# Rescheduled causal-attention phase: longer lag between softmax, transposes and value products, reordered query tiles, moved projections and layer norms

A Trainium2 kernel in raw Bass, reviewed for correctness before it was run.

## The reference

~~~python
import numpy as np
import jax
import jax.numpy as jnp
def _softmax(x, axis=-1):
    return jax.nn.softmax(x, axis=axis)
def _gelu(x):
    return jax.nn.gelu(x, approximate=True)
def _silu(x):
    return jax.nn.silu(x)
def _sigmoid(x):
    return jax.nn.sigmoid(x)
def _layernorm(x, axis=-1, eps=1e-05):
    m = jnp.mean(x, axis=axis, keepdims=True)
    v = jnp.var(x, axis=axis, keepdims=True)
    return (x - m) / jnp.sqrt(v + eps)
def _scatter_add(tgt, idx, src, axis=0):
    return tgt.at[idx].add(src)
def _segment_sum(src, seg, n):
    return jax.ops.segment_sum(src, seg, n)
kernel_name = 'mk_seq_preln_d1_jaxref_r8_59a183'
def setup_inputs(seed: int=0):
    np.random.seed(seed)
    _w = jnp.asarray
    def _L0_attn_setup():
        import jax, jax.numpy as jnp
        import numpy as np
        B, S, E, H, D = (4, 256, 128, 16, 64)
        def _large_negative_number(dtype):
            return jnp.asarray(-0.7 * jnp.finfo(dtype).max, dtype=dtype)
        key = jax.random.key(seed)
        k1, k2, k3 = jax.random.split(key, 3)
        x = jax.random.normal(k1, (B, S, E), dtype=jnp.float32)
        qkv_w = jax.random.normal(k2, (E, H, 3 * D), dtype=jnp.float32) * (1.0 / np.sqrt(E))
        qkv_b = jnp.zeros((H, 3 * D), dtype=jnp.float32)
        out_w = jax.random.normal(k3, (H, D, E), dtype=jnp.float32) * (1.0 / np.sqrt(H * D))
        out_b = jnp.zeros((E,), dtype=jnp.float32)
        return {'x': x, 'qkv_w': qkv_w, 'qkv_b': qkv_b, 'out_w': out_w, 'out_b': out_b}
    _L0_attn_in = _L0_attn_setup()
    def _L0_ffn_setup():
        import jax, jax.numpy as jnp
        import numpy as np
        DIM = 128
        DEPTH = 6
        HEADS = 16
        DIM_HEAD = 64
        WINDOW = 32
        INNER = HEADS * DIM_HEAD
        DIM_INNER = int(DIM * 4 * 2 / 3)
        QK_SCALE = 8.0
        def shift_tokens(t):
            a, s = jnp.split(t, 2, -1)
            s = jnp.pad(s, ((0, 0), (1, 0), (0, 0)))[:, :-1]
            return jnp.concatenate([a, s], -1)
        def l2norm(t):
            return t / jnp.maximum(jnp.linalg.norm(t, axis=-1, keepdims=True), 1e-12)
        def rotate_half(x):
            x1, x2 = jnp.split(x, 2, -1)
            return jnp.concatenate([-x2, x1], -1)
        def rotary_tables(n):
            half = jnp.arange(0, DIM_HEAD, 2, dtype=jnp.float32)
            inv_freq = 1.0 / 10000.0 ** (half / DIM_HEAD)
            t = jnp.arange(n, dtype=jnp.float32)
            freqs = t[:, None] * inv_freq[None, :]
            freqs = jnp.concatenate([freqs, freqs], -1)
            base_scale = (half + 0.4 * DIM_HEAD) / (1.4 * DIM_HEAD)
            power = (t - n // 2) / (WINDOW // 2)
            scale = base_scale[None, :] ** power[:, None]
            scale = jnp.concatenate([scale, scale], -1)
            return (freqs, scale)
        def local_attention(q, k, v):
            b, h, n, d = q.shape
            w = WINDOW
            nw = n // w
            bq = q.reshape(b, h, nw, w, d)
            bk = k.reshape(b, h, nw, w, d)
            bv = v.reshape(b, h, nw, w, d)
            def look(t):
                p = jnp.pad(t, ((0, 0), (0, 0), (1, 0), (0, 0), (0, 0)))
                return jnp.concatenate([p[:, :, :nw], p[:, :, 1:]], axis=3)
            bk2, bv2 = (look(bk), look(bv))
            seq = jnp.arange(n).reshape(nw, w)
            seq_p = jnp.pad(seq, ((1, 0), (0, 0)), constant_values=-1)
            jt = jnp.concatenate([seq_p[:nw], seq_p[1:]], axis=1)
            it = seq[:, :, None]
            jb = jt[:, None, :]
            mask = (it < jb) | (it > jb + w) | (jb == -1)
            sim = jnp.einsum('bhwie,bhwje->bhwij', bq, bk2) * QK_SCALE
            sim = jnp.where(mask, -jnp.finfo(sim.dtype).max, sim)
            attn = jax.nn.softmax(sim, -1)
            out = jnp.einsum('bhwij,bhwje->bhwie', attn, bv2)
            return out.reshape(b, h, n, d)
        def attn_layer(x, Wqkv, qs, ksc, Wo):
            b, n, _ = x.shape
            qkv = x @ Wqkv
            q, k, v = jnp.split(qkv, 3, -1)
            sh = lambda t: t.reshape(b, n, HEADS, DIM_HEAD).transpose(0, 2, 1, 3)
            q, k, v = (sh(q), sh(k), sh(v))
            q = l2norm(q) * qs
            k = l2norm(k) * ksc
            freqs, scale = rotary_tables(n)
            cos, sin = (jnp.cos(freqs), jnp.sin(freqs))
            q = q * cos * scale + rotate_half(q) * sin * scale
            inv = 1.0 / scale
            k = k * cos * inv + rotate_half(k) * sin * inv
            out = local_attention(q, k, v)
            out = out.transpose(0, 2, 1, 3).reshape(b, n, INNER)
            return out @ Wo
        def ffn_layer(x, g, bln, W1, b1, W2, b2):
            mu = x.mean(-1, keepdims=True)
            var = ((x - mu) ** 2).mean(-1, keepdims=True)
            xn = (x - mu) / jnp.sqrt(var + 1e-05) * g + bln
            hg = xn @ W1 + b1
            a, gate = jnp.split(hg, 2, -1)
            return a * jax.nn.gelu(gate, approximate=False) @ W2 + b2
        key = jax.random.key(seed)
        ks = jax.random.split(key, 8)
        B, N = (2, 256)
        init = lambda k, shape: jax.random.normal(k, shape, jnp.float32) * 0.02
        return {'x': jax.random.normal(ks[0], (B, N, DIM), jnp.float32), 'Wqkv': init(ks[1], (DEPTH, DIM, 3 * INNER)), 'q_scale': jnp.ones((DEPTH, DIM_HEAD), jnp.float32), 'k_scale': jnp.ones((DEPTH, DIM_HEAD), jnp.float32), 'Wo': init(ks[2], (DEPTH, INNER, DIM)), 'ln_g': jnp.ones((DEPTH, DIM), jnp.float32), 'ln_b': jnp.zeros((DEPTH, DIM), jnp.float32), 'W1': init(ks[3], (DEPTH, DIM, 2 * DIM_INNER)), 'b1': jnp.zeros((DEPTH, 2 * DIM_INNER), jnp.float32), 'W2': init(ks[4], (DEPTH, DIM_INNER, DIM)), 'b2': jnp.zeros((DEPTH, DIM), jnp.float32)}
    _L0_ffn_in = _L0_ffn_setup()
    _d = {'L0_attn_x': _L0_attn_in['x'], 'L0_attn_qkv_w': _L0_attn_in['qkv_w'], 'L0_attn_qkv_b': _L0_attn_in['qkv_b'], 'L0_attn_out_w': _L0_attn_in['out_w'], 'L0_attn_out_b': _L0_attn_in['out_b'], 'L0_ffn_Wqkv': _L0_ffn_in['Wqkv'], 'L0_ffn_q_scale': _L0_ffn_in['q_scale'], 'L0_ffn_k_scale': _L0_ffn_in['k_scale'], 'L0_ffn_Wo': _L0_ffn_in['Wo'], 'L0_ffn_ln_g': _L0_ffn_in['ln_g'], 'L0_ffn_ln_b': _L0_ffn_in['ln_b'], 'L0_ffn_W1': _L0_ffn_in['W1'], 'L0_ffn_b1': _L0_ffn_in['b1'], 'L0_ffn_W2': _L0_ffn_in['W2'], 'L0_ffn_b2': _L0_ffn_in['b2']}
    _x0 = _d['L0_attn_x']
    _d['L0_attn_x'] = jax.random.normal(jax.random.fold_in(jax.random.key(seed), 1), (8, 512, 128), dtype=_x0.dtype)
    del _x0
    return _d
def reference(L0_attn_x, L0_attn_qkv_w, L0_attn_qkv_b, L0_attn_out_w, L0_attn_out_b, L0_ffn_Wqkv, L0_ffn_q_scale, L0_ffn_k_scale, L0_ffn_Wo, L0_ffn_ln_g, L0_ffn_ln_b, L0_ffn_W1, L0_ffn_b1, L0_ffn_W2, L0_ffn_b2):
    def _L0_attn_ref(x, qkv_w, qkv_b, out_w, out_b):
        import jax, jax.numpy as jnp
        import numpy as np
        B, S, E, H, D = (4, 256, 128, 16, 64)
        def _large_negative_number(dtype):
            return jnp.asarray(-0.7 * jnp.finfo(dtype).max, dtype=dtype)
        qkv = jnp.einsum('bse,ehd->bshd', x, qkv_w) + qkv_b
        q, k, v = jnp.split(qkv, 3, axis=-1)
        logits = jnp.einsum('bqhd,bkhd->bhqk', q, k)
        logits = logits / jnp.sqrt(jnp.asarray(q.shape[-1], logits.dtype))
        mask = jnp.tril(jnp.ones((q.shape[1], q.shape[1]), dtype=jnp.bool_))
        logits = jnp.where(mask, logits, _large_negative_number(logits.dtype))
        probs = jax.nn.softmax(logits, axis=-1)
        attn = jnp.einsum('bhqk,bkhd->bqhd', probs, v)
        return jnp.einsum('bqhd,hde->bqe', attn, out_w) + out_b
    def _L0_ffn_ref(x, Wqkv, q_scale, k_scale, Wo, ln_g, ln_b, W1, b1, W2, b2):
        import jax, jax.numpy as jnp
        import numpy as np
        DIM = 128
        DEPTH = 6
        HEADS = 16
        DIM_HEAD = 64
        WINDOW = 32
        INNER = HEADS * DIM_HEAD
        DIM_INNER = int(DIM * 4 * 2 / 3)
        QK_SCALE = 8.0
        def shift_tokens(t):
            a, s = jnp.split(t, 2, -1)
            s = jnp.pad(s, ((0, 0), (1, 0), (0, 0)))[:, :-1]
            return jnp.concatenate([a, s], -1)
        def l2norm(t):
            return t / jnp.maximum(jnp.linalg.norm(t, axis=-1, keepdims=True), 1e-12)
        def rotate_half(x):
            x1, x2 = jnp.split(x, 2, -1)
            return jnp.concatenate([-x2, x1], -1)
        def rotary_tables(n):
            half = jnp.arange(0, DIM_HEAD, 2, dtype=jnp.float32)
            inv_freq = 1.0 / 10000.0 ** (half / DIM_HEAD)
            t = jnp.arange(n, dtype=jnp.float32)
            freqs = t[:, None] * inv_freq[None, :]
            freqs = jnp.concatenate([freqs, freqs], -1)
            base_scale = (half + 0.4 * DIM_HEAD) / (1.4 * DIM_HEAD)
            power = (t - n // 2) / (WINDOW // 2)
            scale = base_scale[None, :] ** power[:, None]
            scale = jnp.concatenate([scale, scale], -1)
            return (freqs, scale)
        def local_attention(q, k, v):
            b, h, n, d = q.shape
            w = WINDOW
            nw = n // w
            bq = q.reshape(b, h, nw, w, d)
            bk = k.reshape(b, h, nw, w, d)
            bv = v.reshape(b, h, nw, w, d)
            def look(t):
                p = jnp.pad(t, ((0, 0), (0, 0), (1, 0), (0, 0), (0, 0)))
                return jnp.concatenate([p[:, :, :nw], p[:, :, 1:]], axis=3)
            bk2, bv2 = (look(bk), look(bv))
            seq = jnp.arange(n).reshape(nw, w)
            seq_p = jnp.pad(seq, ((1, 0), (0, 0)), constant_values=-1)
            jt = jnp.concatenate([seq_p[:nw], seq_p[1:]], axis=1)
            it = seq[:, :, None]
            jb = jt[:, None, :]
            mask = (it < jb) | (it > jb + w) | (jb == -1)
            sim = jnp.einsum('bhwie,bhwje->bhwij', bq, bk2) * QK_SCALE
            sim = jnp.where(mask, -jnp.finfo(sim.dtype).max, sim)
            attn = jax.nn.softmax(sim, -1)
            out = jnp.einsum('bhwij,bhwje->bhwie', attn, bv2)
            return out.reshape(b, h, n, d)
        def attn_layer(x, Wqkv, qs, ksc, Wo):
            b, n, _ = x.shape
            qkv = x @ Wqkv
            q, k, v = jnp.split(qkv, 3, -1)
            sh = lambda t: t.reshape(b, n, HEADS, DIM_HEAD).transpose(0, 2, 1, 3)
            q, k, v = (sh(q), sh(k), sh(v))
            q = l2norm(q) * qs
            k = l2norm(k) * ksc
            freqs, scale = rotary_tables(n)
            cos, sin = (jnp.cos(freqs), jnp.sin(freqs))
            q = q * cos * scale + rotate_half(q) * sin * scale
            inv = 1.0 / scale
            k = k * cos * inv + rotate_half(k) * sin * inv
            out = local_attention(q, k, v)
            out = out.transpose(0, 2, 1, 3).reshape(b, n, INNER)
            return out @ Wo
        def ffn_layer(x, g, bln, W1, b1, W2, b2):
            mu = x.mean(-1, keepdims=True)
            var = ((x - mu) ** 2).mean(-1, keepdims=True)
            xn = (x - mu) / jnp.sqrt(var + 1e-05) * g + bln
            hg = xn @ W1 + b1
            a, gate = jnp.split(hg, 2, -1)
            return a * jax.nn.gelu(gate, approximate=False) @ W2 + b2
        for i in range(DEPTH):
            x = attn_layer(shift_tokens(x), Wqkv[i], q_scale[i], k_scale[i], Wo[i]) + x
            x = ffn_layer(shift_tokens(x), ln_g[i], ln_b[i], W1[i], b1[i], W2[i], b2[i]) + x
        return x
    x = L0_attn_x
    x = x + _L0_attn_ref(_layernorm(x, axis=-1), L0_attn_qkv_w, L0_attn_qkv_b, L0_attn_out_w, L0_attn_out_b)
    x = x + _L0_ffn_ref(_layernorm(x, axis=-1), L0_ffn_Wqkv, L0_ffn_q_scale, L0_ffn_k_scale, L0_ffn_Wo, L0_ffn_ln_g, L0_ffn_ln_b, L0_ffn_W1, L0_ffn_b1, L0_ffn_W2, L0_ffn_b2)
    return x
_drawn_inputs = setup_inputs
def setup_inputs(seed=0):
    import zlib
    import numpy as np
    out = dict(_drawn_inputs(seed))
    spreads = {'L0_attn_qkv_b': (0.0, 0.1),
     'L0_attn_out_b': (0.0, 0.1),
     'L0_ffn_q_scale': (1.0, 0.6),
     'L0_ffn_k_scale': (1.0, 0.6),
     'L0_ffn_ln_g': (1.0, 0.6),
     'L0_ffn_ln_b': (0.0, 0.8),
     'L0_ffn_b1': (0.0, 0.8),
     'L0_ffn_b2': (0.0, 0.1)}
    factors = {'L0_ffn_W1': 3.671, 'L0_ffn_W2': 3.612}
    for name, (base, spread) in spreads.items():
        noise = np.random.default_rng([zlib.crc32(name.encode()), seed]).standard_normal(out[name].shape)
        drawn = base * np.exp(spread * noise) if base else spread * noise
        out[name] = jnp.asarray(drawn.astype(out[name].dtype))
    for name, factor in factors.items():
        out[name] = (out[name] * factor).astype(out[name].dtype)
    return out
~~~

## The kernel before

This version passed the check below.

Parts that the change does not touch are left out, as marked.

~~~python
from contextlib import ExitStack
import numpy as np
import concourse.bass as bass
from concourse import mybir
ALU = mybir.AluOpType
ACT = mybir.ActivationFunctionType
AX_X = mybir.AxisListType.X
F32 = mybir.dt.float32
BF16 = mybir.dt.bfloat16
P = 128
BATCH, SEQ, E = 8, 512, 128
HEADS, D = 16, 64
INNER = HEADS * D
PAIRS = HEADS // 2
QTILES = SEQ // P
DEPTH = 6
WINDOW = 32
DIM_INNER = int(E * 4 * 2 / 3)
HCH = -(-DIM_INNER // P)
HROWS = [min(P, DIM_INNER - P * i) for i in range(HCH)]
QK_SCALE = 8.0
EPS = 1e-5
MASKED = -1e30
LN2 = float(np.log(2.0))
NORM_FLOOR = 1e-24
NORM_LIFT = 2.0 ** 20
KT_STEP = P - WINDOW
KTILES = (SEQ - P) // KT_STEP + 1
GROUPS = HEADS // 4
STEPS = GROUPS * KTILES
QK_CHUNKS = 4
QK_PER_ITEM = QTILES * QK_CHUNKS
V_PER_ITEM = 2 * KTILES
O_PER_ITEM = 2 * KTILES
A_STEPS = HEADS * QTILES
QK_AT = {0: (0, 2, 2), 1: (0, 2, 3),
         2: (0, 3, 0), 3: (0, 3, 1), 4: (0, 3, 2), 5: (0, 3, 3),
         9: (1, 0, 0), 10: (1, 0, 1), 11: (1, 0, 2), 12: (1, 0, 3),
         14: (1, 1, 0), 15: (1, 1, 1), 16: (1, 1, 2), 17: (1, 1, 3),
         18: (1, 2, 0), 19: (1, 2, 1)}
V_AT = {6: (0, 2), 7: (0, 3), 8: (0, 4), 13: (1, 0), 16: (1, 1)}
NORM_AT = {19: (1, 1), 3: (0, 2), 7: (0, 3), 14: (1, 0)}
TURN_AT = {0: (0, 1, 0), 1: (0, 1, 1), 2: (0, 1, 2), 3: (0, 1, 3),
           4: (0, 2, 0), 5: (0, 2, 1), 6: (0, 2, 2), 7: (0, 2, 3),
           8: (0, 3, 0), 9: (0, 3, 1), 10: (0, 3, 2), 11: (0, 3, 3),
           15: (1, 0, 0), 16: (1, 0, 1), 17: (1, 0, 2), 18: (1, 0, 3)}
def rotary_constants():
    f = np.float32
    half = np.arange(0, D, 2, dtype=f)
    inv_freq = f(1.0) / f(10000.0) ** (half / f(D))
    t = np.arange(SEQ, dtype=f)
    freqs = t[:, None] * inv_freq[None, :]
    base_scale = (half + f(0.4 * D)) / f(1.4 * D)
    power = (t - SEQ // 2) / f(WINDOW // 2)
    scale = base_scale[None, :] ** power[:, None]
    cos, sin = np.cos(freqs), np.sin(freqs)
    inv = f(1.0) / scale
    cos_t = np.stack([cos * scale, cos * inv * f(QK_SCALE)])
    sin_t = np.stack([sin * scale, sin * inv * f(QK_SCALE)])
    return (np.concatenate([cos_t, cos_t], -1).astype(f), np.concatenate([-sin_t, sin_t], -1).astype(f))
def mask_constants():
    d = np.arange(P)[:, None] - np.arange(P)[None, :]
    causal = np.where(d >= 0, 0.0, MASKED).astype(np.float32)
    band = np.where((d >= 0) & (d <= WINDOW), 0.0, MASKED).astype(np.float32)
    return causal, np.tile(band, (1, 4))
N_CONST = 4 + 2 + 2 + 6 + 1 + 2 + 2 * HCH + 1
WL_DMAS = 16 * (2 + HCH)
def build(nc, T, out, depth=DEPTH):
    ITEMS = depth * BATCH
    with ExitStack() as ctx:
        def sb(name, shape, dt=F32):
            return ctx.enter_context(nc.sbuf_tensor(name, shape, dt))
        def psum(name):
            return ctx.enter_context(nc.psum_tensor(name, [P, 512], F32))
        def sem(name):
            return ctx.enter_context(nc.semaphore(name))
        YB = SEQ + 1
# ... lines 78 to 84 left out
        V = sb("V", [P, KTILES, INNER])
# ... lines 86 to 95 left out
        start = attnT[:].rearrange("p c q -> p (c q)")
        base_c = start[:, 0:512].rearrange("p (r t d) -> p r t d", r=2, t=QTILES)
        base_s = start[:, 512:1024].rearrange("p (r t d) -> p r t d", r=2, t=QTILES)
        scale_d = start[:, 1024:1024 + 2 * DEPTH * D].rearrange("p (r c) -> p r c", r=2)
        scale_sw = start[:, 2048:2048 + 2 * DEPTH * D].rearrange("p (r c) -> p r c", r=2)
        tab_c = sb("tab_c", [P, DEPTH, 2, QTILES, D])
        tab_s = sb("tab_s", [P, DEPTH, 2, QTILES, D])
        identf = sb("identf", [P, P])
        identb = sb("identb", [P, P], BF16)
# ... lines 105 to 125 left out
        ri = sb("ri", [P, 4 * STEPS])
        x_tok = probT[:, 0]
        pj = [psum(f"pj{i}") for i in range(2)]
        pt = psum("pt")
        px = psum("px")
        ps = [psum(f"ps{i}") for i in range(2)]
        po = [psum(f"po{i}") for i in range(2)]
        pa, pf = po
        pturn = [pt, px]
        names = """const_in consts wa_in wq_in wl_in x_in x_turned x_copied x1_sum x_kept x1_stored x1_in zeroed
            ln_src ln_mean ln_centred ln_squared ln_var ln_log ln_rstd ln_scaled ln_done
            xs_ok qk_mm squared summed rotated added n2_ok rn_log rn_ok q_normed k_normed tqk tqk_out
            v_mm v_out scored maxed exped recipd pnorm pturned pt_out pv_done o_out wo_half y1
            gate_mm gate_out a_mm gelu prod w2_mm y2 tabs
            aq_mm aq_out ak_mm ak_out av_mm av_out a_scored a_maxed a_exped a_recip a_norm a_turned
            a_pt_even a_pt_odd a_pv a_o_out a_wo y0 fin_add fin_turned fin_out stored""".split()
        S = {k: sem(k) for k in names}
        block = ctx.enter_context(nc.Block())
        def first(n):
            return isinstance(n, int) and n == 0
        def second(n):
            return isinstance(n, int) and n == 1
        def at(n, i):
            return (n, i) if i >= 0 else (n - 1, i + STEPS)
        def at_a(b, s):
            return (b, s) if s >= 0 else (b - 1, s + A_STEPS)
        def ln_first(b):
            return 0 if first(b) else 2 * b - 1
        def ln_second(b):
            return 2 * BATCH - 1 if isinstance(b, int) and b == BATCH - 1 else 2 * b + 2
        def pair_tile(s):
            return s // (2 * QTILES), s % (2 * QTILES) // 2
        @block.sync
        def _(sp):
            with nc.allow_non_contiguous_dma(reason="small vectors, once"):
                sp.dma_start(x_tok[:], T["x"][0].rearrange("(t p) e -> p t e", p=P)).then_inc(S["x_in"], 16)
                c = S["const_in"]
                sp.dma_start(identf[:], T["ident"]).then_inc(c, 16)
                sp.dma_start(mask_f, T["masks"]).then_inc(c, 16)
                for j in range(3):
                    sp.dma_start(w_qkv[:, 0, j * INNER:(j + 1) * INNER].rearrange("e (h d) -> e h d", d=D),
                                 T["a_qkv_w"][:, :, j * D:(j + 1) * D]).then_inc(S["wa_in"], 16)
                sp.dma_start(w_out[:], T["a_out_w"].rearrange("(c two) d e -> (two d) c e", two=2)).then_inc(S["wa_in"], 16)
                qkv_b = T["a_qkv_b"].rearrange("(c two) (j d) -> j two d c", two=2, j=3)
                for j, dst in enumerate((bq, bk, bv)):
                    for two in range(2):
                        sp.dma_start(dst[two * D:(two + 1) * D, :], qkv_b[j, two]).then_inc(c, 16)
                sp.dma_start(b_out[:], T["a_out_b"].unsqueeze(1)).then_inc(c, 16)
                for r in range(2):
                    sp.dma_start(base_c[:, r], T["rot_c"][r].rearrange("(t p) d -> p t d", p=P)).then_inc(c, 16)
                    sp.dma_start(base_s[:, r], T["rot_s"][r].rearrange("(t p) d -> p t d", p=P)).then_inc(c, 16)
                for r, name in enumerate(("q_scale", "k_scale")):
                    flat = T[name].rearrange("l d -> (l d)").unsqueeze(0).to_broadcast([P, DEPTH * D])
                    sp.dma_start(scale_d[:, r], flat).then_inc(c, 16)
                sp.dma_start(ln_gb[:, 0], T["ln_g"].rearrange("l e -> e l")).then_inc(c, 16)
                sp.dma_start(ln_gb[:, 1], T["ln_b"].rearrange("l e -> e l")).then_inc(c, 16)
                for ag in range(2):
                    for i in range(HCH):
                        lo = ag * DIM_INNER + i * P
                        sp.dma_start(b1[0:HROWS[i], ag, i], T["b1"][:, lo:lo + HROWS[i]].rearrange("l e -> e l")).then_inc(c, 16)
                sp.dma_start(b2[:], T["b2"].rearrange("l e -> e l")).then_inc(c, 16)
                sp.dma_start(w_qkv[:, 1], T["Wqkv"][0]).then_inc(S["wq_in"], 16)
                with sp.Fori(1, BATCH) as b:
# ... lines 189 to 225 left out
        def _(pe):
# ... lines 227 to 234 left out
            def turn_x(b):
                pe.wait_ge(S["x_in"], b * 16 + 16)
                if not first(b):
                    pe.wait_ge(S["aq_out"], b * PAIRS)
                for t in range(QTILES):
                    m = pe.transpose(pj[0][:, t * P:(t + 1) * P], x_tok[:, t], identf[:])
                m.then_inc(S["x_turned"], 1)
            def x_mean(b):
                if not first(b):
                    pe.wait_ge(S["ak_out"], b * PAIRS)
                pe.wait_ge(S["x_copied"], b + 1)
                mean(pj[1], ln_first(b), xs)
            def project_qk_a(b, c):
                if c == 0:
                    pe.wait_ge(S["ln_done"], b + 1)
                elif c == 2 and not first(b):
                    pe.wait_ge(S["ln_centred"], ln_second(b - 1) + 1)
                elif c == 2:
                    pe.wait_ge(S["av_out"], 2 * QTILES - 1)
                else:
                    pe.wait_ge(S["aq_out"], b * PAIRS + c)
# ... lines 256 to 258 left out
                elif c == 2:
                    pe.wait_ge(S["av_out"], 2 * QTILES)
                elif c > 0:
                    pe.wait_ge(S["ak_out"], b * PAIRS + c)
                pe.matmul(pj[1][:], w_qkv[:, 0, INNER + c * P:INNER + (c + 1) * P], xn[:], start=True, stop=True).then_inc(S["ak_mm"], 1)
            def project_v_a(b, t):
                for g in range(2):
                    if t == 0:
                        pe.wait_ge(S["aq_out"] if g == 0 else S["ak_out"], b * PAIRS + 2)
                    else:
                        pe.wait_ge(S["av_out"], b * (2 * QTILES) + 2 * t + g - 1)
                    lo = 2 * INNER + g * 512
                    pe.matmul(pj[g][:], xn[:, t * P:(t + 1) * P], w_qkv[:, 0, lo:lo + 512], start=True, stop=True).then_inc(S["av_mm"], 1)
            def score_a(b, s):
                c, qt = pair_tile(s)
                r = (s % 2) * D
                if s % (2 * QTILES) == 0:
                    pe.wait_ge(S["ak_out"], b * PAIRS + c + 1)
                if not (first(b) and s < 2):
                    pe.wait_ge(S["a_exped"], b * A_STEPS + s - 1)
                n = (qt + 1) * P
                pe.matmul(ps[s % 2][:, n - P:n], identb[:], causal[:], start=True, stop=False, skip_group_check=True)
                pe.matmul(ps[s % 2][:, 0:n], qT[r:r + D, c, qt * P:n], kT[r:r + D, c, 0:n],
                          start=False, stop=True, skip_group_check=True).then_inc(S["a_scored"], 1)
            def turn_a(b, s):
                qt = pair_tile(s)[1]
                pe.wait_ge(S["a_norm"], b * A_STEPS + s + 1)
                if not (first(b) and s < 2):
                    pe.wait_ge(S["a_pt_odd"] if s % 2 else S["a_pt_even"], b * (A_STEPS // 2) + s // 2)
                for kt in range(qt + 1):
                    m = pe.transpose(pturn[s % 2][:, kt * P:(kt + 1) * P], prob[:, s % 4, kt * P:(kt + 1) * P], identf[:])
                m.then_inc(S["a_turned"], 1)
            def weigh_a(b, s):
                c, qt = pair_tile(s)
                pe.wait_ge(S["a_pt_even"], b * (A_STEPS // 2) + s // 2 + 1)
                pe.wait_ge(S["a_pt_odd"], b * (A_STEPS // 2) + s // 2 + 1)
                if c == 0:
                    pe.wait_ge(S["av_out"], b * (2 * QTILES) + 2 * qt + 2)
                if qt == 0:
                    if not (first(b) and c < 2):
                        pe.wait_ge(S["a_o_out"], b * PAIRS + c - 1)
                    if c == 1 and not first(b):
                        pe.wait_ge(S["x1_sum"], b)
                for kt in range(qt + 1):
                    for r in range(2):
                        h = 2 * c + r
                        m = pe.matmul(po[c % 2][r * D:(r + 1) * D, qt * P:(qt + 1) * P], V[:, kt, h * D:(h + 1) * D],
                                      probT_a[:, (s + r) % 8, kt * P:(kt + 1) * P], start=(kt == 0), stop=(kt == qt),
                                      skip_group_check=True)
                m.then_inc(S["a_pv"], 1)
            def project_out_a(b, c):
                if c == 0:
                    pe.wait_ge(S["a_o_out"], b * PAIRS + PAIRS)
                m = pe.matmul(po[1][:], w_out[:, c], attnT[:, c], start=(c == 0), stop=(c == PAIRS - 1))
                if c == PAIRS - 1:
                    m.then_inc(S["a_wo"], 1)
            def sequence(b, before=True, after=True):
                for s in range(A_STEPS):
                    score_a(b, s)
                    if s >= 2 or before:
                        turn_a(*at_a(b, s - 2))
                    if s % 2 == 1 and (s >= 5 or before):
                        weigh_a(*at_a(b, s - 5))
                    if 3 <= s < 3 + QTILES:
                        project_v_a(b, s - 3)
                    if s % 8 == 5 and 5 < s < 56:
                        project_qk_a(b, s // 8 + 1)
                    if before:
                        if 5 <= s < 9:
                            project_out_a(b - 1, 2 * (s - 5))
                            project_out_a(b - 1, 2 * (s - 5) + 1)
                        if s == 10:
                            pe.wait_ge(S["av_out"], b * (2 * QTILES) + 2 * QTILES - 1)
                            pe.wait_ge(S["x1_sum"], b)
                            mean(pj[0], ln_second(b - 1))
                        if s == 12:
                            pe.wait_ge(S["av_out"], b * (2 * QTILES) + 2 * QTILES)
                            variance(pj[1], ln_second(b - 1))
                    if after:
                        if s == 55:
                            turn_x(b + 1)
                        if s == 57:
                            x_mean(b + 1)
                        if s == 59:
                            variance(pj[0], ln_first(b + 1))
                        if s == 61:
                            project_qk_a(b + 1, 0)
                        if s == 62:
                            project_qk_a(b + 1, 1)
            turn_x(0)
            x_mean(0)
            variance(pj[0], ln_first(0))
            project_qk_a(0, 0)
            project_qk_a(0, 1)
            sequence(0, before=False)
            with pe.Fori(1, BATCH - 1) as b:
                sequence(b)
            sequence(BATCH - 1, after=False)
            turn_a(BATCH - 1, A_STEPS - 2)
            weigh_a(BATCH - 1, A_STEPS - 4)
            turn_a(BATCH - 1, A_STEPS - 1)
            weigh_a(BATCH - 1, A_STEPS - 2)
            for c in range(PAIRS):
                project_out_a(BATCH - 1, c)
            pe.wait_ge(S["x1_sum"], BATCH)
            mean(pj[0], ln_second(BATCH - 1))
            variance(pj[1], ln_second(BATCH - 1))
            def project_qk(n, t, c):
                if t == 0 and c == 0:
                    pe.wait_ge(S["xs_ok"], n + 1)
                    pe.wait_ge(S["wq_in"], 16 * (n // BATCH) + 16)
                if t == 0 and c < 2:
                    if not first(n):
                        pe.wait_ge(S["v_out"], n * V_PER_ITEM - 1 + c)
                elif t == 1:
                    pe.wait_ge(S["v_out"], n * V_PER_ITEM + 1 + c)
                else:
                    pe.wait_ge(S["rotated"], n * QK_PER_ITEM + t * QK_CHUNKS + c - 1)
                pe.matmul(pj[c % 2][:], xs[:, t * P:(t + 1) * P], w_qkv[:, bass.ds((n // BATCH + 1) % 2, 1), c * 512:(c + 1) * 512].rearrange("p o c -> p (o c)"),
                          start=True, stop=True).then_inc(S["qk_mm"], 1)
            def project_v(n, kt):
                for g in range(2):
                    if kt < 3:
                        before = {0: QK_CHUNKS, 1: QK_CHUNKS + 2, 2: 4 * QK_CHUNKS}[kt]
                        pe.wait_ge(S["rotated"], n * QK_PER_ITEM + before - 1 + g)
                    else:
                        pe.wait_ge(S["v_out"], n * V_PER_ITEM + 2 * kt - 1 + g)
                    lo = 2 * INNER + g * 512
                    pe.matmul(pj[g][:], xs[:, kt * KT_STEP:kt * KT_STEP + P], w_qkv[:, bass.ds((n // BATCH + 1) % 2, 1), lo:lo + 512].rearrange("p o c -> p (o c)"),
                              start=True, stop=True).then_inc(S["v_mm"], 1)
            def turn_qk(n, t, j):
                if j < 2:
                    pe.wait_ge(S["q_normed"], n * QTILES + t + 1)
                else:
                    pe.wait_ge(S["k_normed"], n * (2 * QTILES) + 2 * t + j - 1)
                if not (first(n) and t == 0 and j == 0):
                    pe.wait_ge(S["tqk_out"], n * QK_PER_ITEM + t * QK_CHUNKS + j)
# ... lines 396 to 398 left out
            def score(n, i):
                kt, g = divmod(i, GROUPS)
                if g == 0 and kt < QTILES:
                    pe.wait_ge(S["tqk_out"], n * QK_PER_ITEM + (kt + 1) * QK_CHUNKS)
                if not (first(n) and i < 2):
# ... lines 404 to 481 left out
            def item(n, before=True, after=True):
                def is_on(table, i):
                    return i in table and (after or not table[i][0])
                for i in range(STEPS):
                    score(n, i)
# ... lines 487 to 496 left out
                    if before:
                        ffn_share(n, i, 0)
                    if i >= 2 or before:
                        turn(*at(n, i - 2))
                    if i >= 4 or before:
                        weigh(*at(n, i - 3))
                    if is_on(QK_AT, i) and both:
# ... lines 504 to 536 left out
            with pe.Fori(1, BATCH + 1) as b:
                pe.wait_ge(S["fin_add"], b)
                for t in range(QTILES):
                    m = pe.transpose(px[:, t * P:(t + 1) * P], xin[:, t * P:(t + 1) * P], identf[:])
                m.then_inc(S["fin_turned"], 1)
        @block.vector
        def _(dve):
# ... lines 544 to 563 left out
            for l in range(depth):
                for r in range(2):
                    sd = scale_d[:, r, l * D:(l + 1) * D].unsqueeze(1).to_broadcast([P, QTILES, D])
                    ss = scale_sw[:, r, l * D:(l + 1) * D].unsqueeze(1).to_broadcast([P, QTILES, D])
                    dve.tensor_tensor(tab_c[:, l, r], base_c[:, r], sd, ALU.mult)
                    m = dve.tensor_tensor(tab_s[:, l, r], base_s[:, r], ss, ALU.mult)
# ... lines 570 to 573 left out
            def x_centre(b):
                dve.wait_ge(S["x_copied"], b + 1)
                centre(pj[1], ln_first(b), src=xs)
            def x_scale(b):
                dve.wait_ge(S["ln_rstd"], ln_first(b) + 1)
                dve.tensor_tensor(xn[:], xn[:], rstd[:], ALU.mult).then_inc(S["ln_done"], 1)
            def keep_x(b):
                if not first(b):
                    dve.wait_ge(S["x1_stored"], b * 16)
                dve.tensor_scalar(xin[:], xs[:], 1.0, None, ALU.mult).then_inc(S["x_kept"], 1)
            def row_max_a(b, s):
                n = (pair_tile(s)[1] + 1) * P
                dve.wait_ge(S["a_scored"], b * A_STEPS + s + 1)
                dve.tensor_reduce(nm[:, s:s + 1], ps[s % 2][:, 0:n], AX_X, ALU.max, negate=True).then_inc(S["a_maxed"], 1)
            def divide_a(b, s):
                n = (pair_tile(s)[1] + 1) * P
                dve.wait_ge(S["a_exped"], b * A_STEPS + s + 1)
                dve.reciprocal(ri[:, s:s + 1], rs[:, s:s + 1]).then_inc(S["a_recip"], 1)
                dve.wait_ge(S["a_recip"], b * A_STEPS + s + 1)
                dve.tensor_scalar(prob[:, s % 4, 0:n], prob[:, s % 4, 0:n], ri[:, s:s + 1], None, ALU.mult).then_inc(S["a_norm"], 1)
            def copy_turned_a(b, s):
                n = (pair_tile(s)[1] + 1) * P
                dve.wait_ge(S["a_turned"], b * A_STEPS + s + 1)
                if not (first(b) and s < 8):
                    dve.wait_ge(S["a_pv"], b * (A_STEPS // 2) + s // 2 - 3)
                dve.tensor_scalar(probT_a[:, s % 8, 0:n], pturn[0][:, 0:n], 1.0, None, ALU.mult).then_inc(S["a_pt_even"], 1)
            def add_x(b):
                dve.wait_ge(S["a_wo"], b + 1)
                dve.wait_ge(S["x_kept"], b + 1)
                dve.scalar_tensor_tensor(out=xin[:], in0=po[1][:], scalar=b_out[:, 0:1], in1=xin[:], op0=ALU.add, op1=ALU.add).then_inc(S["x1_sum"], 1)
            def y_scale(b):
                dve.wait_ge(S["ln_rstd"], ln_second(b) + 1)
                dve.tensor_tensor(yT[:, bass.ds(b * YB + 1, SEQ)], xc, rstd, ALU.mult).then_inc(S["y0"], 1)
            def sequence(b, before=True, after=True):
                for s in range(A_STEPS):
                    row_max_a(b, s)
                    if s >= 1 or before:
                        divide_a(*at_a(b, s - 1))
                    if s % 2 == 0 and (s >= 2 or before):
                        copy_turned_a(*at_a(b, s - 2))
                    if before:
                        if s == 9:
                            add_x(b - 1)
                        if s == 11:
                            dve.wait_ge(S["x1_sum"], b)
                            centre(pj[0], ln_second(b - 1), dst=xc)
                        if s == 14:
                            y_scale(b - 1)
                    if s == 20:
                        keep_x(b)
                    if after:
                        if s == 56:
                            take_x(b + 1)
                        if s == 58:
                            x_centre(b + 1)
                        if s == 61:
                            x_scale(b + 1)
            take_x(0)
            x_centre(0)
            x_scale(0)
            sequence(0, before=False)
            with dve.Fori(1, BATCH - 1) as b:
                sequence(b)
            sequence(BATCH - 1, after=False)
            divide_a(BATCH - 1, A_STEPS - 1)
            copy_turned_a(BATCH - 1, A_STEPS - 2)
            add_x(BATCH - 1)
            dve.wait_ge(S["x1_sum"], BATCH)
            centre(pj[0], ln_second(BATCH - 1), dst=xc)
            y_scale(BATCH - 1)
            def shift_for_qkv(n):
                if first(n):
                    dve.wait_ge(S["y0"], BATCH)
                else:
                    dve.wait_ge(S["v_mm"], n * V_PER_ITEM)
                shifted((n % BATCH) * YB, xs, S["xs_ok"])
            def rotate(n, t, c):
                u = n * QK_PER_ITEM + t * QK_CHUNKS + c
                r = c // 2
                l = n // BATCH
                dve.wait_ge(S["squared"], u + 1)
                dve.tensor_reduce(n2[:, t % 2, 8 * c:8 * c + 8], sq[:, c % 2].rearrange("p (h d) -> p h d", d=D),
                                  AX_X, ALU.add).then_inc(S["summed"], 1)
                if not (first(n) and t == 0 and c < 2):
                    dve.wait_ge(S["added"], u - 1)
                heads = pj[c % 2][:].rearrange("p (h d) -> p h d", d=D)
                swapped = pj[c % 2][:].rearrange("p (h s j) -> p h s j", s=2, j=D // 2)[:, :, ::-1, :]
# ... lines 661 to 668 left out
            def normalise(n, t):
                dve.wait_ge(S["rn_ok"], n * QTILES + t + 1)
                dve.wait_ge(S["added"], n * QK_PER_ITEM + t * QK_CHUNKS + 2)
                v = qkn[:, t % 2, 0:INNER].rearrange("p (h d) -> p h d", d=D)
# ... lines 673 to 685 left out
            def y_of(n):
                return yT[:, bass.ds((n % BATCH) * YB + 1, SEQ)]
            def add_attention(n):
                dve.wait_ge(S["wo_half"], 2 * n + 2)
# ... lines 690 to 701 left out
            def ffn_product(n, i):
                M = HROWS[i]
# ... lines 704 to 711 left out
            def item(n, before=True, after=True):
                for i in range(STEPS):
                    row_max(n, i)
                    if i >= 1 or before:
                        inverse_sum(*at(n, i - 1))
                    if i >= 2 or before:
                        copy_turned(*at(n, i - 2))
                    if i in NORM_AT and (after or not NORM_AT[i][0]):
                        o, t = NORM_AT[i]
                        normalise(n + o, t)
                    if i == 8 and after:
                        shift_for_qkv(n + 1)
                    if before:
# ... lines 725 to 732 left out
                        if i == 18:
                            add_ffn(n - 1)
                    if i in QK_AT and (after or not QK_AT[i][0]):
                        o, t, c = QK_AT[i]
                        rotate(n + o, t, c)
# ... lines 738 to 768 left out
        def _(act):
            def square_centred(k, src=xn):
                act.wait_ge(S["ln_centred"], k + 1)
                act.activation(rstd[:], src[:], ACT.Square).then_inc(S["ln_squared"], 1)
# ... lines 773 to 779 left out
            act.wait_ge(S["consts"], 1)
            def copy_qk_a(b, c):
                act.wait_ge(S["aq_mm"], b * PAIRS + c + 1)
                act.activation(qT[:, c], pj[0][:], ACT.Identity, bias=bq[:, c:c + 1], scale=1.0 / 8.0).then_inc(S["aq_out"], 1)
                act.wait_ge(S["ak_mm"], b * PAIRS + c + 1)
                act.activation(kT[:, c], pj[1][:], ACT.Identity, bias=bk[:, c:c + 1]).then_inc(S["ak_out"], 1)
            def copy_v_a(b, t):
                for g in range(2):
                    act.wait_ge(S["av_mm"], b * (2 * QTILES) + 2 * t + g + 1)
                    act.activation(V[:, t, g * 512:(g + 1) * 512], pj[g][:], ACT.Copy).then_inc(S["av_out"], 1)
            def exponentials_a(b, s):
                n = (pair_tile(s)[1] + 1) * P
                act.wait_ge(S["a_maxed"], b * A_STEPS + s + 1)
                if not (first(b) and s < 4):
                    act.wait_ge(S["a_turned"], b * A_STEPS + s - 3)
                act.activation(prob[:, s % 4, 0:n], ps[s % 2][:, 0:n], ACT.Exp, bias=nm[:, s:s + 1],
                               accum_out=rs[:, s:s + 1]).then_inc(S["a_exped"], 1)
            def copy_turned_a(b, s):
                n = (pair_tile(s)[1] + 1) * P
                act.wait_ge(S["a_turned"], b * A_STEPS + s + 1)
                if not (first(b) and s < 8):
                    act.wait_ge(S["a_pv"], b * (A_STEPS // 2) + s // 2 - 3)
                act.activation(probT_a[:, s % 8, 0:n], pturn[1][:, 0:n], ACT.Copy).then_inc(S["a_pt_odd"], 1)
            def copy_out_a(b, c):
                act.wait_ge(S["a_pv"], b * (A_STEPS // 2) + QTILES * (c + 1))
                if c == 0 and not first(b):
                    act.wait_ge(S["a_wo"], b)
                act.activation(attnT[:, c], po[c % 2][:], ACT.Identity, bias=bv[:, c:c + 1]).then_inc(S["a_o_out"], 1)
            def sequence(b, before=True, after=True):
                for s in range(A_STEPS):
                    exponentials_a(b, s)
                    if s % 2 == 1 and (s >= 3 or before):
                        copy_turned_a(*at_a(b, s - 2))
                    if s % 8 == 4 and (s > 4 or before):
                        m, k = at_a(b, s - 12)
                        copy_out_a(m, k // 8)
                    if 4 <= s < 4 + QTILES:
                        copy_v_a(b, s - 4)
                    if before:
                        if s == 11:
                            square_centred(ln_second(b - 1), src=xc)
                        if s == 13:
                            inverse_deviation(pj[1], ln_second(b - 1))
                    if s % 8 == 5 and 5 < s < 56:
                        copy_qk_a(b, s // 8 + 1)
                    if after:
                        if s == 58:
                            square_centred(ln_first(b + 1))
                        if s == 60:
                            inverse_deviation(pj[0], ln_first(b + 1))
                        if s == 62:
                            copy_qk_a(b + 1, 0)
                        if s == 63:
                            copy_qk_a(b + 1, 1)
            square_centred(ln_first(0))
            inverse_deviation(pj[0], ln_first(0))
            copy_qk_a(0, 0)
            copy_qk_a(0, 1)
            sequence(0, before=False)
            with act.Fori(1, BATCH - 1) as b:
                sequence(b)
            sequence(BATCH - 1, after=False)
            copy_turned_a(BATCH - 1, A_STEPS - 1)
            copy_out_a(BATCH - 1, PAIRS - 1)
            square_centred(ln_second(BATCH - 1), src=xc)
            inverse_deviation(pj[1], ln_second(BATCH - 1))
            def square(n, t, c):
                u = n * QK_PER_ITEM + t * QK_CHUNKS + c
                act.wait_ge(S["qk_mm"], u + 1)
                if not (first(n) and t == 0 and c < 2):
                    act.wait_ge(S["summed"], u - 1)
                act.activation(sq[:, c % 2], pj[c % 2][:], ACT.Square).then_inc(S["squared"], 1)
            def inverse_norm(n, t):
                act.wait_ge(S["n2_ok"], n * QTILES + t + 1)
                act.activation(rn[:, t % 2], n2[:, t % 2], ACT.Ln, scale=NORM_LIFT).then_inc(S["rn_log"], 1)
                act.wait_ge(S["rn_log"], n * QTILES + t + 1)
                act.activation(rn[:, t % 2], rn[:, t % 2], ACT.Exp, scale=-0.5, bias=lift_c[:, 0:1]).then_inc(S["rn_ok"], 1)
            def copy_qk(n, t, j):
                act.wait_ge(S["tqk"], n * QK_PER_ITEM + t * QK_CHUNKS + j + 1)
                dst = (qT, kT)[j // 2]
# ... lines 860 to 881 left out
            def ffn_gate(n, i):
                M = HROWS[i]
# ... lines 884 to 889 left out
            def ffn_share(n, i):
                if i == 7:
                    square_centred(n - 1 + 2 * BATCH)
                if i == 9:
                    inverse_deviation(pf, n - 1 + 2 * BATCH)
# ... lines 895 to 898 left out
            def item(n, before=True, after=True):
                def is_on(table, i):
                    return i in table and (after or not table[i][0])
                for i in range(STEPS):
                    both = i in QK_AT and i in V_AT
# ... lines 904 to 913 left out
                    if is_on(QK_AT, i - 1) and QK_AT[i - 1][2] == QK_CHUNKS - 1:
                        o, t, c = QK_AT[i - 1]
                        inverse_norm(n + o, t)
                    if i % 2 == 1 and (i >= 5 or before):
                        copy_out(*at(n, i - 4))
                    if is_on(QK_AT, i) and both:
# ... lines 920 to 955 left out
        def _(pool):
# ... lines 957 to 965 left out
            def normalise(n, t):
                pool.wait_ge(S["rn_ok"], n * QTILES + t + 1)
                pool.wait_ge(S["added"], n * QK_PER_ITEM + (t + 1) * QK_CHUNKS)
                for c in range(2):
# ... lines 970 to 973 left out
            def item(n, before=True, after=True):
                for i in range(STEPS):
                    if i >= 1 or before:
                        divide(*at(n, i - 1))
                    if i in NORM_AT and (after or not NORM_AT[i][0]):
                        o, t = NORM_AT[i]
                        normalise(n + o, t)
                    if i in QK_AT and (after or not QK_AT[i][0]):
                        o, t, c = QK_AT[i]
                        add(n + o, t, c)
# ... lines 984 to 997 left out
_INS = {'x': 'L0_attn_x', 'a_qkv_w': 'L0_attn_qkv_w', 'a_qkv_b': 'L0_attn_qkv_b', 'a_out_w': 'L0_attn_out_w',
# ... lines 999 to 1001 left out
def kernel(**inputs):
# ... lines 1003 to 1006 left out
    def give(name, a):
        a = np.ascontiguousarray(a)
        arrays[f"in_{name}"] = a
        T[name] = nc.dram_tensor(f"in_{name}", a.shape, mybir.dt.from_np(a.dtype), kind="ExternalInput").ap()
# ... lines 1011 to 1018 left out
    T["x1"] = nc.dram_tensor("x1", (BATCH, E, SEQ), F32, kind="Internal").ap()
    out = nc.dram_tensor("out_0", (BATCH, SEQ, E), F32, kind="ExternalOutput").ap()
    build(nc, T, out)
    return _run(nc, [arrays], core_ids=[0]).results[0]["out_0"]
~~~

## The change

The change gives the tensor engine more slack in the first attention phase by transposing probabilities three steps after their scores instead of two, with the value products and PSUM evacuations shifted to match. Query tiles within a head pair run in the order 0, 1, 3, 2, so the longest tile is not followed directly by the next pair's shortest one. The projections of queries and keys move to fixed steps given by `QK_A_AT`, and the next batch element's layer norm starts earlier. Buffers and semaphores stay the same; only the places of the calls in each engine's stream move.

~~~diff
--- before.py
+++ after.py
@@ -32,8 +32,9 @@
 QK_PER_ITEM = QTILES * QK_CHUNKS
 V_PER_ITEM = 2 * KTILES
 O_PER_ITEM = 2 * KTILES
 A_STEPS = HEADS * QTILES
+QK_A_AT = {14: 2, 19: 3, 27: 4, 35: 5, 43: 6, 51: 7}
 QK_AT = {0: (0, 2, 2), 1: (0, 2, 3),
          2: (0, 3, 0), 3: (0, 3, 1), 4: (0, 3, 2), 5: (0, 3, 3),
          9: (1, 0, 0), 10: (1, 0, 1), 11: (1, 0, 2), 12: (1, 0, 3),
          14: (1, 1, 0), 15: (1, 1, 1), 16: (1, 1, 2), 17: (1, 1, 3),
@@ -153,9 +154,9 @@
             return 0 if first(b) else 2 * b - 1
         def ln_second(b):
             return 2 * BATCH - 1 if isinstance(b, int) and b == BATCH - 1 else 2 * b + 2
         def pair_tile(s):
-            return s // (2 * QTILES), s % (2 * QTILES) // 2
+            return s // (2 * QTILES), (0, 1, 3, 2)[s % (2 * QTILES) // 2]
         @block.sync
         def _(sp):
             with nc.allow_non_contiguous_dma(reason="small vectors, once"):
                 sp.dma_start(x_tok[:], T["x"][0].rearrange("(t p) e -> p t e", p=P)).then_inc(S["x_in"], 16)
@@ -293,9 +294,9 @@
                 pe.wait_ge(S["a_pt_even"], b * (A_STEPS // 2) + s // 2 + 1)
                 pe.wait_ge(S["a_pt_odd"], b * (A_STEPS // 2) + s // 2 + 1)
                 if c == 0:
                     pe.wait_ge(S["av_out"], b * (2 * QTILES) + 2 * qt + 2)
-                if qt == 0:
+                if s % (2 * QTILES) == 0:
                     if not (first(b) and c < 2):
                         pe.wait_ge(S["a_o_out"], b * PAIRS + c - 1)
                     if c == 1 and not first(b):
                         pe.wait_ge(S["x1_sum"], b)
@@ -314,33 +315,33 @@
                     m.then_inc(S["a_wo"], 1)
             def sequence(b, before=True, after=True):
                 for s in range(A_STEPS):
                     score_a(b, s)
-                    if s >= 2 or before:
-                        turn_a(*at_a(b, s - 2))
-                    if s % 2 == 1 and (s >= 5 or before):
-                        weigh_a(*at_a(b, s - 5))
-                    if 3 <= s < 3 + QTILES:
-                        project_v_a(b, s - 3)
-                    if s % 8 == 5 and 5 < s < 56:
-                        project_qk_a(b, s // 8 + 1)
+                    if s >= 3 or before:
+                        turn_a(*at_a(b, s - 3))
+                    if s % 2 == 0 and (s >= 6 or before):
+                        weigh_a(*at_a(b, s - 6))
+                    if 4 <= s < 4 + QTILES:
+                        project_v_a(b, s - 4)
+                    if s in QK_A_AT:
+                        project_qk_a(b, QK_A_AT[s])
                     if before:
-                        if 5 <= s < 9:
-                            project_out_a(b - 1, 2 * (s - 5))
-                            project_out_a(b - 1, 2 * (s - 5) + 1)
-                        if s == 10:
+                        if 6 <= s < 10:
+                            project_out_a(b - 1, 2 * (s - 6))
+                            project_out_a(b - 1, 2 * (s - 6) + 1)
+                        if s == 11:
                             pe.wait_ge(S["av_out"], b * (2 * QTILES) + 2 * QTILES - 1)
                             pe.wait_ge(S["x1_sum"], b)
                             mean(pj[0], ln_second(b - 1))
-                        if s == 12:
+                        if s == 13:
                             pe.wait_ge(S["av_out"], b * (2 * QTILES) + 2 * QTILES)
                             variance(pj[1], ln_second(b - 1))
                     if after:
-                        if s == 55:
+                        if s == 53:
                             turn_x(b + 1)
+                        if s == 54:
+                            x_mean(b + 1)
                         if s == 57:
-                            x_mean(b + 1)
-                        if s == 59:
                             variance(pj[0], ln_first(b + 1))
                         if s == 61:
                             project_qk_a(b + 1, 0)
                         if s == 62:
@@ -353,12 +354,12 @@
             sequence(0, before=False)
             with pe.Fori(1, BATCH - 1) as b:
                 sequence(b)
             sequence(BATCH - 1, after=False)
-            turn_a(BATCH - 1, A_STEPS - 2)
-            weigh_a(BATCH - 1, A_STEPS - 4)
-            turn_a(BATCH - 1, A_STEPS - 1)
-            weigh_a(BATCH - 1, A_STEPS - 2)
+            for s in range(A_STEPS - 3, A_STEPS):
+                turn_a(BATCH - 1, s)
+            for s in range(A_STEPS - 6, A_STEPS, 2):
+                weigh_a(BATCH - 1, s)
             for c in range(PAIRS):
                 project_out_a(BATCH - 1, c)
             pe.wait_ge(S["x1_sum"], BATCH)
             mean(pj[0], ln_second(BATCH - 1))
@@ -608,26 +609,26 @@
                 for s in range(A_STEPS):
                     row_max_a(b, s)
                     if s >= 1 or before:
                         divide_a(*at_a(b, s - 1))
-                    if s % 2 == 0 and (s >= 2 or before):
-                        copy_turned_a(*at_a(b, s - 2))
+                    if s % 2 == 1 and (s >= 3 or before):
+                        copy_turned_a(*at_a(b, s - 3))
                     if before:
-                        if s == 9:
+                        if s == 10:
                             add_x(b - 1)
-                        if s == 11:
+                        if s == 12:
                             dve.wait_ge(S["x1_sum"], b)
                             centre(pj[0], ln_second(b - 1), dst=xc)
-                        if s == 14:
+                        if s == 15:
                             y_scale(b - 1)
                     if s == 20:
                         keep_x(b)
                     if after:
-                        if s == 56:
+                        if s == 53:
                             take_x(b + 1)
-                        if s == 58:
+                        if s == 55:
                             x_centre(b + 1)
-                        if s == 61:
+                        if s == 59:
                             x_scale(b + 1)
             take_x(0)
             x_centre(0)
             x_scale(0)
@@ -807,26 +808,26 @@
                 act.activation(attnT[:, c], po[c % 2][:], ACT.Identity, bias=bv[:, c:c + 1]).then_inc(S["a_o_out"], 1)
             def sequence(b, before=True, after=True):
                 for s in range(A_STEPS):
                     exponentials_a(b, s)
-                    if s % 2 == 1 and (s >= 3 or before):
-                        copy_turned_a(*at_a(b, s - 2))
-                    if s % 8 == 4 and (s > 4 or before):
-                        m, k = at_a(b, s - 12)
+                    if s % 2 == 0 and (s >= 4 or before):
+                        copy_turned_a(*at_a(b, s - 3))
+                    if s % 8 == 5 and (s > 5 or before):
+                        m, k = at_a(b, s - 13)
                         copy_out_a(m, k // 8)
-                    if 4 <= s < 4 + QTILES:
-                        copy_v_a(b, s - 4)
+                    if 5 <= s < 5 + QTILES:
+                        copy_v_a(b, s - 5)
                     if before:
-                        if s == 11:
+                        if s == 12:
                             square_centred(ln_second(b - 1), src=xc)
-                        if s == 13:
+                        if s == 14:
                             inverse_deviation(pj[1], ln_second(b - 1))
-                    if s % 8 == 5 and 5 < s < 56:
-                        copy_qk_a(b, s // 8 + 1)
+                    if s in QK_A_AT:
+                        copy_qk_a(b, QK_A_AT[s])
                     if after:
+                        if s == 56:
+                            square_centred(ln_first(b + 1))
                         if s == 58:
-                            square_centred(ln_first(b + 1))
-                        if s == 60:
                             inverse_deviation(pj[0], ln_first(b + 1))
                         if s == 62:
                             copy_qk_a(b + 1, 0)
                         if s == 63:
~~~

## The check

The check is the build for the chip, then a run in the instruction-level simulator with its race detector on. The run must end, and the outputs must be finite and agree with the reference within bounds. The ways it can end:

A. it passes
B. a data race: two accesses to the same memory (SBUF, PSUM or DRAM) that nothing orders, a PSUM bank conflict among them
C. a semaphore race: a wait that different increments can meet, or an increment or clear that is not ordered with a wait and can change what the wait sees
D. deadlock or hang: instructions wait on each other for ever, whether the build finds the cycle, the simulator stops, or the run times out
E. NaN or inf turns up in an output or on the way
F. wrong values: finite, but they differ from the reference by more than the check allows
G. a read of memory that was never written or still holds another tile's data, or an access out of bounds
H. the build refuses the kernel: no space, an operand or instruction that the hardware rules do not allow, or a check of the builder such as low-precision accumulation
I. the chip stops the program with an error

## The review, before the run

The shift touches three streams that meet only through counted semaphores. Each stream's steady state and its drain after the last batch element both have to match the new lag.

**Probabilities, `prob[:, s % 4]`.** `exponentials_a` waits `a_turned >= b*64 + s - 3`, which is the turn of step s-4. PE now issues that turn at its step s-1, ahead of `score_a(b, s)`. Four slots suffice and there is no cycle.

**`pturn` and `probT_a`.** `turn_a(s-3)` needs the copy of s-5. DVE makes it at its step s-2 when s is odd, and ACT at its step s-2 when s is even. `weigh_a(s-6)` needs copies s-6 (DVE step s-3) and s-5 (ACT step s-2). Slot reuse waits `a_pv >= s//2 - 3`, exactly the weigh of s-8. Safe in steady state.

**Query order.** `n` comes from the same `pair_tile` in scores, exponentials, turns and copies, so no unwritten column is read. `s % (2 * QTILES) == 0` selects the same steps as `qt == 0`. For c = 0 the third weigh asks `av_out >= 8b + 8` at PE step 10, and the V copies end at ACT step 8. `copy_out_a` waits for all four tiles, so their order does not matter. Each accumulation group in `po` closes before the next start in its quadrants.

**`pj` banks.** The use order is unchanged: V at 4–7, mean 11, variance 13, QK 14/19/27/35/43/51, `turn_x` 53, `x_mean` 54, variance 57, QK 61/62. At step 14, ACT runs `inverse_deviation` before `copy_qk_a`, so PE's wait for `pj[1]` can be met.

**`po[1]`, `attnT`, `V`.** The last weigh of b-1 is at PE step 4, `copy_out_a(b-1, 7)` at ACT step 5, output projection at 6–9 and `add_x` at 10. The weigh for c = 1 at 14 waits `x1_sum >= b`. `copy_v_a` follows `copy_out_a` in ACT order, so V is not overwritten early.

**`xn`, `xs`, `rstd`.** `x_centre(b+1)` overwrites `xn` after an `ln_mean` that follows PE's last projection at 51. `x_scale` at 59 precedes QK at 61. Safe.

**Drains after `sequence(BATCH - 1, after=False)`.**
- PE: the sequence ends with turn 60 and weigh 56. The tail does turns 61–63 and weighs 58, 60, 62. Complete.
- DVE: step 63 copies 60, and the tail copies 62. Complete.
- ACT: odd copies now run at even steps, `copy_turned_a(*at_a(b, s - 3))`, so the last one inside the sequence is step 62, copying 59. In other batches, 61 and 63 are done at steps 0 and 2 of the next sequence. The last batch has no next sequence, and the unchanged tail has only `copy_turned_a(BATCH - 1, A_STEPS - 1)`, step 63. Nothing copies step 61. The old schedule copied 61 at step 63, so one tail copy was then enough.

**With numbers.** After batch 7's sequence `a_pt_odd` is 7·32 + 30 = 254. PE's `turn_a(7, 61)` asks for 254 and passes, and `turn_a(7, 62)` uses the even counter and passes. `a_turned` is then 7·64 + 63 = 511. `turn_a(7, 63)` waits `a_pt_odd >= 7*32 + 31 = 255`. ACT's next instruction, `copy_turned_a(7, 63)`, waits `a_turned >= 448 + 64 = 512`, which only `turn_a(7, 63)` can supply. PE and ACT wait on each other. DVE stops in `add_x(7)` on `a_wo >= 8`, and the FFN phase never starts.

Nothing before this point looks unordered, so a race report should not come first. The build rules are untouched: no new tile, operand or instruction form. The least trusted place is ACT's unchanged drain, against the new parity and lag in its `sequence`.

Chances: A 2%, B 2%, C 1%, D 92%, E 0.5%, F 1%, G 0.5%, H 0.5%, I 0.5%.

Forecast: D

## The result

The version deadlocked.

~~~text
DeadlockException: Deadlock detected!
simulate(): machine quiescent with 11 timeline(s) still parked — deadlock:
  core 0 I-104: parked on SemWait { wait: SyncWait { sync_type: semaphore, id: 108, ant_name: Some("x1_sum"), wait_mode: sem_ge_imm, wait_value: Some(8), wait_reg: None }, receive_overhead_ns: 0 }
  core 0 I-2806: parked on DeviceAcquire { device: Engine { engine: PE, component: WAIT_STAGE }, role: OTHER, parts: DeviceParts { mask: 65535, mode: 0 } }
  core 0 I-2806: parked on SemWait { wait: SyncWait { sync_type: semaphore, id: 169, ant_name: Some("a_pt_odd"), wait_mode: sem_ge_imm, wait_value: Some(255), wait_reg: None }, receive_overhead_ns: 29 }
  core 0 I-2807: parked on DeviceAcquire { device: Engine { engine: PE, component: WAIT_STAGE }, role: OTHER, parts: DeviceParts { mask: 65535, mode: 0 } }
  core 0 I-2808: parked on DeviceAcquire { device: Engine { engine: PE, component: WAIT_STAGE }, role: OTHER, parts: DeviceParts { mask: 65535, mode: 0 } }
  core 0 I-2810: parked on DeviceAcquire { device: Engine { engine: PE, component: WAIT_STAGE }, role: OTHER, parts: DeviceParts { mask: 65535, mode: 0 } }
  core 0 I-6476: parked on SemWait { wait: SyncWait { sync_type: semaphore, id: 172, ant_name: Some("a_wo"), wait_mode: sem_ge_imm, wait_value: Some(8), wait_reg: None }, receive_overhead_ns: 11 }
  core 0 I-8908: parked on SemWait { wait: SyncWait { sync_type: semaphore, id: 167, ant_name: Some("a_turned"), wait_mode: sem_ge_imm, wait_value: Some(512), wait_reg: None }, receive_overhead_ns: 4 }
  core 0 I-9949: parked on SemWait { wait: SyncWait { sync_type: semaphore, id: 173, ant_name: Some("y0"), wait_mode: sem_ge_imm, wait_value: Some(8), wait_reg: None }, receive_overhead_ns: 8 }
  Core 0: PE waits for ACT, ACT waits for PE.
  The program has branches, so an instruction said to be still to come may never run.
  Core 0: PE is stuck at I-2806 (Matmult, kernel.py:290): a_pt_odd (Sem169) is 254 and must be >= 255. ACT I-8909 (Activation, kernel.py:803) would add 1, but comes 1 instruction after I-8908, where ACT is stuck.
  Core 0: ACT is stuck at I-8908 (EventSemaphore, just before kernel.py:803): a_turned (Sem167) is 511 and must be >= 512. PE I-2808 (Matmult, kernel.py:290) would add 1, but comes 2 instructions after I-2806, where PE is stuck.
  Core 0: PL is stuck at I-9949 (EventSemaphore, just before kernel.py:962): y0 (Sem173) is 7 and must be >= 8. DVE I-6482 (TensorTensor, kernel.py:607) would add 1, but comes 4 instructions after I-6476, where DVE is stuck.
[cut]
~~~

## The repair

A later version passed the same check. Against the failing version:

~~~diff
--- before.py
+++ after.py
@@ -834,18 +834,19 @@
                             copy_qk_a(b + 1, 1)
             square_centred(ln_first(0))
             inverse_deviation(pj[0], ln_first(0))
             copy_qk_a(0, 0)
             copy_qk_a(0, 1)
             sequence(0, before=False)
             with act.Fori(1, BATCH - 1) as b:
                 sequence(b)
             sequence(BATCH - 1, after=False)
+            copy_turned_a(BATCH - 1, A_STEPS - 3)
             copy_turned_a(BATCH - 1, A_STEPS - 1)
             copy_out_a(BATCH - 1, PAIRS - 1)
             square_centred(ln_second(BATCH - 1), src=xc)
             inverse_deviation(pj[1], ln_second(BATCH - 1))
             def square(n, t, c):
                 u = n * QK_PER_ITEM + t * QK_CHUNKS + c
                 act.wait_ge(S["qk_mm"], u + 1)
                 if not (first(n) and t == 0 and c < 2):
                     act.wait_ge(S["summed"], u - 1)
~~~

## Why

**The fault.** The ACT `sequence` now copies odd steps with
`if s % 2 == 0 and (s >= 4 or before):`
`copy_turned_a(*at_a(b, s - 3))`
where it used to copy `s - 2` at odd steps. The drain after the last batch element stayed as it was: only `copy_turned_a(BATCH - 1, A_STEPS - 1)`, that is step 63.

The old rule made its last copy at step 63, of step 61, so one drain copy finished the phase. Under the new rule the last even step is 62, and it copies 59. For batch elements 0 to 6, steps 61 and 63 are copied at steps 0 and 2 of the next `sequence`. Batch element 7 has no successor, so its step 61 is never copied.

**The counters.**
- ACT has raised `a_pt_odd` 32 times for each of seven elements and 30 times for the eighth (steps 1, 3, …, 59): 7·32 + 30 = 254.
- PE has raised `a_turned` 7·64 + 63 = 511 times, through step 62.

**Waiter and holder in code order.**
- In the PE stream, the drain loop `for s in range(A_STEPS - 3, A_STEPS):` reaches `turn_a(7, 61)`, which needs `a_pt_odd` at 254 and passes. `turn_a(7, 62)` needs `a_pt_even` at 255. DVE's odd-step copies of 0 to 60 give 224 + 31 = 255, so it passes. `turn_a(7, 63)` comes next and needs `a_pt_odd` at 224 + 31 = 255.
- In the ACT stream, the copy of 59 at step 62 is followed by `exponentials_a(7, 63)` (`after=False` leaves out the `copy_qk_a` calls), and then directly by the drain copy of 63. That copy first waits `a_turned` at 448 + 64 = 512 and only afterwards raises `a_pt_odd`.

PE therefore waits for 255, which ACT would reach only after the 512 that PE itself has to supply. The tool shows this: `a_pt_odd (Sem169) is 254 and must be >= 255` and `a_turned (Sem167) is 511 and must be >= 512`. Step 63 has `qt` 2 under the new order, so `turn_a` issues three transposes. That fits the first being I-2806 and the increment sitting on I-2808.

**What follows from it.** PE never reaches `project_out_a(7, …)`, so DVE parks on `a_wo` at 8 in `add_x(7)`. `x1_sum` and `y0` then stay below 8, which parks I-104 and the Pool engine.

**The repair.** It adds one line, `copy_turned_a(BATCH - 1, A_STEPS - 3)`, before the old drain copy. Both of its waits are already met: `a_turned` at 510, and `a_pv` at 224 + 30 − 3 = 251 against 253 reached by the weigh of step 56. It empties `pturn[1]` into slot 5 of `probT_a` and brings `a_pt_odd` to 255. PE then turns 63, `a_turned` reaches 512, ACT copies 63, and the last weighs find 254, 255 and 256.

This is a cure. It restores the copy whose data the weigh of step 60 reads, and no wait is loosened. It is the only changed line, and that version passed the whole check. The new tile order in `pair_tile`, `QK_A_AT`, the moved layer-norm steps and the PE and DVE drains are not part of the fault.

The evidence does not settle whether the new schedule is faster. The tool text is also cut, and the part shown does not name the engine of I-104.

## On a chip

The chip would hang too: the instruction streams and the semaphore values they wait for come from the code, and nothing in the cycle is special to the simulator. The Trainium skill, page "Debugging Trainium Hangs", lists an unsatisfiable set of semaphore waits as a cause of kernel hangs that end in an execution timeout. A run on a chip is not shown.

## The review in hindsight

The review was right. The deciding step was to treat the drain of each stream as a separate count and compare the last call inside `sequence` with the first call after it. For PE and DVE the two met. For ACT they did not: "the last one inside the sequence is step 62, copying 59", while the tail began at 63.

It then put numbers on the gap, 254 against 255 and 511 against 512, which are the values the tool printed. It also named the downstream stop of DVE on `a_wo >= 8`.

One check made this firm. It asked whether `turn_a(7, 61)` and `turn_a(7, 62)` could still pass, and so placed the stop at `turn_a(7, 63)` and not earlier. No real flaw shows in the steps that the runs bear on.

## What to carry to other kernels

When the lag or parity of a call in a software-pipelined loop changes, recount the drain of every engine: the last index handled inside the loop plus the drain calls must cover every index once. A steady state that works can hide a missing drain call, because each later trip finishes the work of the one before and only the last trip has no successor. Engines that shared a lag need not need the same drain: here DVE's single copy still sufficed after its change of parity, and ACT's did not.
